# A change to a kernel

A Trainium2 kernel in raw Bass. Each change is traced through the code before it is run; then its result is given, and at the end why.

## The inputs

From the reference program:

~~~python
kernel_name = 'mk_prb_d1_jaxref_r8_18a394'
~~~

The reference program's inputs, by name, type and shape:

~~~text
L0_attn_x: float32 [8, 512, 128]
L0_attn_c_attn_w: float32 [384, 128]
L0_attn_c_attn_b: float32 [384]
L0_attn_q2l_w: float32 [32, 8]
L0_attn_q2l_b: float32 [32]
L0_attn_kv2l_w: float32 [32, 8]
L0_attn_kv2l_b: float32 [32]
L0_attn_l2o_w: float32 [8, 32]
L0_attn_l2o_b: float32 [8]
L0_attn_wqk_w: float32 [32, 32]
L0_attn_wqk_b: float32 [32]
L0_attn_cproj_w: float32 [128, 128]
L0_attn_cproj_b: float32 [128]
L0_ffn_router_w: float32 [7, 128]
L0_ffn_routing_bias: float32 [7]
L0_ffn_sw1: float32 [352, 128]
L0_ffn_sw2: float32 [128, 352]
L0_ffn_sw3: float32 [352, 128]
L0_ffn_ew1: float32 [7, 352, 128]
L0_ffn_ew2: float32 [7, 128, 352]
L0_ffn_ew3: float32 [7, 352, 128]
~~~

## The kernel

This version passes the check below. Parts that the changes do not touch are left out, as marked.

~~~python
import numpy as np
import concourse.bass as bass
from concourse import mybir
from contextlib import ExitStack
F32 = mybir.dt.float32
F32R = mybir.dt.float32r
BF16 = mybir.dt.bfloat16
I32 = mybir.dt.int32
U32 = mybir.dt.uint32
ALU = mybir.AluOpType
ACT = mybir.ActivationFunctionType
AX = mybir.AxisListType
B, T, C = 8, 512, 128
H = 16
HD = C // H
L = 32
I = 352
E = 7
P = 128
N = B * T
NT = N // P
HG = P // L
G_PER_PAIR = H // HG
PAIRS = B // 2
PT = 2 * T
QT = T // P
STEPS = PAIRS * H
GROUPS = STEPS // HG
SLOTS = 5
SBANKS = 3
KROWS = 3 * L
SROWS = KROWS + 2
VW = HD + 1
VB = H + 2
PW = [T - P * j for j in range(QT)]
PCOLS = T + P
IC = [P, P, I - 2 * P]
TC = 512
TT = TC // P
CHUNKS = N // TC
CW = C + 2
YRING = 4
ETILES = NT + E - 1
# ... lines 44 to 50 stand in the diff
def columns(**widths):
    at, out = 0, {}
    for name, w in widths.items():
        out[name] = slice(at, at + w)
        at += w
    return out, at
EARLY, EARLY_W = columns(ident=P, wvr=VB * HD)
FOLD, FOLD_W = columns(oproj=G_PER_PAIR * C, kvT=G_PER_PAIR * C, cprojT=C, cproj_b=C, cbv=C, out_b=1, kvb=1,
                       router_b=E, rank=E, tri=P, ones=P, thresh=NT, tileno=ETABLE, ids=NT)
SHARED, SHARED_W = columns(wq1=2 * C, b1=2, w13s=2 * I, w2s=3 * C)
LATE, LATE_W = columns(cosr=T, sinr=T, mask=T, wqk=P, wqk_b=1, lat_b=4)
def packed(table, width, **parts):
    out = np.zeros((P, width), np.float32)
    for name, where in table.items():
        part = np.asarray(parts[name], np.float32)
        out[:, where] = part.reshape(P, -1)
    return out
def key_tile(b, slot):
    return slot if b == 0 else QT - 1 - slot
def prob_at(b, j):
    return (j if b == 0 else QT - 1 - j), (0 if 2 * PW[j] < PCOLS else PCOLS - PW[j])
def shape_constants():
    inv = (1.0 / np.float32(10000.0) ** (np.arange(0, L, 2, dtype=np.float32) / np.float32(L))).astype(np.float32)
    ang = np.outer(np.arange(T, dtype=np.float32), inv).astype(np.float32)
    cos = np.repeat(np.cos(ang), 2, axis=1).T
    sin = np.repeat(np.sin(ang), 2, axis=1).T
    sign = np.where(np.arange(L) % 2 == 0, -1.0, 1.0)[:, None]
    mask = np.zeros((P, T), np.float32)
    mask[:, T - P:] = np.where(np.arange(P)[None, :] <= np.arange(P)[:, None], 0.0, MASKED)
    r = np.arange(P)
    pad = np.zeros((P, 4, CW), np.float32)
    pad[:, :, C + 1] = N + (4 * r[:, None] + np.arange(4)[None, :]) % (2 * P)
    return {
# ... lines 84 to 87 left out
        "cosr": np.tile(cos, (HG, 1)).astype(np.float32),
        "sinr": np.tile(sin * sign, (HG, 1)).astype(np.float32),
# ... lines 90 to 95 left out
def build(nc, d, out):
    ctx = ExitStack()
    with ctx:
        def keep(name, shape, dt):
            return ctx.enter_context(nc.sbuf_tensor(name, shape, dt))
        def sem(name):
            return ctx.enter_context(nc.semaphore(name))
# ... lines 103 to 108 left out
        dkq = keep("dkq", [P, 4, 2, PT], F32R)
        w13 = dkq[:].rearrange("p k g n -> p (k g n)")[:, 0:E * 2 * I].bitcast(F32).rearrange("p (e i) -> p e i", e=E)
        w13_in, mixed_out = sem("w13_in"), sem("mixed_out")
        attn_stack = ExitStack()
        with attn_stack:
# ... lines 114 to 117 left out
            wl2 = sb("wl2", [KROWS, 4, P], F32R)
            v_all = sb("v_all", [P, NT, VB, VW], F32)
            stk = sb("stk", [KROWS, 2, 2, PT], F32R)
            prologue(nc, d, bank, sem, early, tile_expert, const_row, wout, wl2, v_all, late, stk, dkq, latent, sorted_x, out)
            attention(nc, d, bank, sem, sb, early, late, wout, wl2, v_all, stk, dkq, w13, w13_in, mixed_out, latent, out)
        experts(nc, d, bank, sem, early, w13, w13_in, mixed_out, tile_expert, const_row, sorted_x, out)
def prologue(nc, d, bank, sem, early, tile_expert, const_row, wout, wl2, v_all, late, stk, dkq, latent, sorted_x, out):
    tmp = ExitStack()
    with tmp:
# ... lines 127 to 138 left out
        wl2_raw = sb("wl2_raw", [KROWS, 4, P], F32)
# ... lines 140 to 165 left out
        before, cnt, nt_e, end_e, off_e = (sb(name, [P, E], F32) for name in ("before", "cnt", "nt_e", "end_e",
                                                                             "off_e"))
        tot = pr
        tk1, tk2, tq1, tq2 = (dkq[:, kind, 1, :].bitcast(F32) for kind in range(4))
# ... lines 170 to 181 left out
        cosr, sinr, wqk = late[:, LATE["cosr"]], late[:, LATE["sinr"]], late[:, LATE["wqk"]]
        wqk_b, lat_b = late[:, LATE["wqk_b"]], late[:, LATE["lat_b"]]
# ... lines 184 to 215 left out
        def groups_of(s):
            return [j for j, ts in enumerate(VGROUPS) if ts[-1] // TT == ORDER[s]]
        PIECES = [(k, f, ab) for k in (1, 0) for f in range(2) for ab in range(2)]
# ... lines 219 to 221 left out
        with nc.Block() as block:
            @block.sync
            def _(sp):
                for s, i in enumerate(ORDER):
                    if s >= XRING:
                        sp.wait_ge(xn_ready, TT * (s - XRING + 1))
                        sp.wait_ge(stats_ready, s - XRING + 1)
                    sp.dma_start(x[:, i % XRING, :, :], X3[:, TT * i:TT * (i + 1), :]).then_inc(x_in[i], 16)
                    if s == XRING - 1:
                        sp.dma_start(shared[:], d["shared"]).then_inc(shared_in, 16)
                sp.dma_start(wl2_raw[:], d["wl2"]).then_inc(wl2_in, 16)
                sp.dma_start(late[:], d["late"]).then_inc(late_in, 16)
                def store_base(c):
                    sp.wait_ge(so_added, c + 1)
                    sp.dma_start(out[TC * c:TC * (c + 1), :].rearrange("(t p) c -> p t c", p=P),
                                 x[:, c % XRING, :, :]).then_inc(base_out[c % XRING], 16)
                def reload(c):
                    sp.wait_ge(base_out[c % XRING], 16)
                    sp.dma_start(x[:, c % XRING, :, :], X3[:, TT * c:TT * (c + 1), :]).then_inc(x_again[c % XRING], 16)
                for c in range(CHUNKS):
                    cols = slice(TC * c, TC * (c + 1))
                    sp.wait_ge(qk_high, 2 * c + 2)
                    sp.wait_ge(qk_low, 2 * c + 2)
                    if c == 2:
                        sp.wait_ge(latent_out, 64)
                    for hl, tile in enumerate((qkH, qkL)):
                        sp.dma_start(latent[hl, :, :, cols].rearrange("k c n -> c k n"), tile[:].bitcast(F32)
                                     ).then_inc(latent_out, 16)
                    if c == 2:
                        for G in range(2):
                            for r, hl in enumerate((0, 0, 1)):
                                sp.dma_start(stk[L * r:L * (r + 1), G, :, :].bitcast(F32),
                                             latent[hl, :, L * G:L * (G + 1), 0:PT].rearrange("k i n -> i k n")
# ... lines 255 to 260 left out
                sp.wait_ge(latent_out, 32 * CHUNKS)
                for i in range(XRING):
                    sp.wait_ge(base_out[i], 32)
                sp.wait_ge(late_in, 16)
                sp.wait_ge(stk_set, 96)
            @block.gpsimd
            def _(pool):
# ... lines 268 to 282 left out
                def add_halves(t1, t2, f, used, added):
                    half = slice(T * f, T * (f + 1))
                    pool.wait_ge(fb_used, used)
                    nc.gpsimd.tensor_tensor(t1[:, half], t1[:, half], t2[:, half], ALU.add).then_inc(added, 1)
                def low_half(kind, full, high, f, ready, low):
                    half = slice(T * f, T * (f + 1))
                    pool.wait_ge(ready, f + 1)
                    nc.gpsimd.tensor_tensor(dkq[:, kind, 0, half], full[:, half], dkq[:, high, 0, half].bitcast(F32),
# ... lines 291 to 301 left out
                add_halves(tq1, tq2, 0, 6, q0_added)
                low_half(KL, tk1, KH, 0, k0_high, k0_low)
                scatter(3)
                add_halves(tq1, tq2, 1, 8, q0_added)
                low_half(KL, tk1, KH, 1, k0_high, k0_low)
                scatter(5)
                low_half(QL, tq2, QH, 0, q0_full, q0_low)
                scatter(5)
                low_half(QL, tq2, QH, 1, q0_full, q0_low)
# ... lines 311 to 314 left out
            def _(act):
                act.dma_start(early[:], d["early"]).then_inc(early_in, 16)
                act.dma_start(fold[:], d["fold"]).then_inc(fold_in, 16)
                def root(s):
                    act.wait_ge(var_ready, s + 1)
                    cols = slice(TT * ORDER[s], TT * (ORDER[s] + 1))
                    nc.scalar.activation(sd[:, cols], sd[:, cols], ACT.Sqrt).then_inc(sd_ready, 1)
                def normalise(s):
                    act.wait_ge(rstd_ready, s + 1)
                    for t in range(TT * ORDER[s], TT * (ORDER[s] + 1)):
                        nc.scalar.activation(xn[:, t, 0:C], x[:, ORDER[s] % XRING, t % TT, :], ACT.Identity,
                                             bias=shift[:, t:t + 1], scale=rstd[:, t:t + 1]).then_inc(xn_ready, 1)
# ... lines 327 to 329 left out
                def copy_values(j):
# ... lines 331 to 333 left out
                    rows = v_all[:, ts[0]:ts[-1] + 1, :, :].rearrange("p t b w -> p (t b) w")
                    nc.scalar.copy(rows[:, :, 0:HD], VBK[j % 2][:, 0:len(ts) * VB * HD].rearrange("p (a w) -> p a w", w=HD)
# ... lines 336 to 342 left out
                for s in range(CHUNKS):
# ... lines 344 to 357 left out
                    if s == 6:
                        act.wait_ge(wl2_in, 16)
                        nc.scalar.copy(wl2[:], wl2_raw[:]).then_inc(wl_high, 1)
                for j in groups_of(CHUNKS - 1):
                    copy_values(j)
                def latent_high(c):
                    if c:
                        act.wait_ge(latent_out, 32 * c)
                    for k in range(2):
                        act.wait_ge(qk_ready, 2 * c + k + 1)
                        nc.scalar.activation(qkH[:, k, :], QB[k][:], ACT.Identity, bias=b1[:, k:k + 1]
                                             ).then_inc(qk_high, 1)
                def key_high(f):
                    half = slice(T * f, T * (f + 1))
                    act.wait_ge(k0_added, f + 1)
                    nc.scalar.copy(dkq[:, KH, 0, half], tk1[:, half]).then_inc(k0_high, 1)
                def query_high(f):
                    half = slice(T * f, T * (f + 1))
                    act.wait_ge(q0_ready, f + 1)
                    nc.scalar.activation(dkq[:, QH, 0, half], FB[:], ACT.Identity, bias=wqk_b).then_inc(q0_high, 1)
                    nc.scalar.activation(tq2[:, half], FB[:], ACT.Identity, bias=wqk_b).then_inc(q0_full, 1)
# ... lines 379 to 400 left out
            def _(pe):
# ... lines 402 to 408 left out
                def values(s):
                    for j in groups_of(s):
# ... lines 411 to 413 left out
                        for k, t in enumerate(VGROUPS[j]):
# ... lines 415 to 460 left out
                def shared_hidden(c, k):
# ... lines 462 to 464 left out
                    for half in range(2):
                        cols = slice(half * I + P * k, half * I + P * k + IC[k])
# ... lines 467 to 469 left out
                def project(c, place):
                    if (c, place) not in PROJECT:
                        return
                    n = PROJECT[c, place]
                    k, f, ab = PIECES[n]
                    if n == 0:
                        pe.wait_ge(stk_set, 96)
                        pe.wait_ge(wl_low, 1)
                        pe.wait_ge(pos_ready, 1)
                    else:
                        pe.wait_ge(fb_used, n)
                    nc.tensor.matmul(FB[:], wl2[:, 2 * k + ab, :], stk[:, 0, k, T * f:T * (f + 1)], start=True, stop=True
                                     ).then_inc(fb_ready, 1)
                def query_product(f):
# ... lines 484 to 487 left out
                    nc.tensor.matmul(FB[:], wqk, tq1[:, T * f:T * (f + 1)], start=True, stop=True).then_inc(q0_ready, 1)
# ... lines 489 to 508 left out
                for c in range(CHUNKS):
                    pe.wait_ge(xc_low, c + 1)
                    latents(c)
                    project(c, 0)
# ... lines 513 to 517 left out
                    project(c, 1)
                    shared_hidden(c, 1)
                    shared_hidden(c, 2)
                    project(c, 2)
# ... lines 522 to 528 left out
            def _(dve):
# ... lines 530 to 542 left out
                def inverse(s):
                    cols = slice(TT * ORDER[s], TT * (ORDER[s] + 1))
# ... lines 545 to 575 left out
                nc.vector.tensor_tensor(wl2[L:2 * L, :, :], wl2_raw[L:2 * L, :, :], wl2[L:2 * L, :, :].bitcast(F32),
# ... lines 577 to 582 left out
                def clip_logits():
                    dve.wait_ge(v_copied, len(VGROUPS))
                    chain(nc.vector.tensor_tensor(lg[:], v_all[:, :, H, 0:E].rearrange("p t e -> p e t"),
                                                  router_b.unsqueeze(2).to_broadcast([P, E, NT]), ALU.add))
# ... lines 587 to 591 left out
                def best_probability():
                    chain(nc.vector.tensor_reduce(pm[:], pr[:].rearrange("p e t -> p t e"), AX.X, ALU.max))
                    chain(nc.vector.tensor_tensor(oh[:], pr[:], pm[:].unsqueeze(1).to_broadcast([P, E, NT]),
                                                  ALU.is_equal))
                def first_best():
                    chain(nc.vector.tensor_tensor(oh[:], oh[:], rank.unsqueeze(2).to_broadcast([P, E, NT]), ALU.mult))
                    chain(nc.vector.tensor_reduce(ms[:], oh[:].rearrange("p e t -> p t e"), AX.X, ALU.max))
                def one_hot():
                    nc.vector.tensor_tensor(oh[:], oh[:], ms[:].unsqueeze(1).to_broadcast([P, E, NT]),
# ... lines 601 to 617 left out
                def count_tiles():
# ... lines 619 to 621 left out
                    chain(nc.vector.tensor_tensor(lg[:], cnt[:].unsqueeze(2).to_broadcast([P, E, NT]),
                                                  thresh.unsqueeze(1).to_broadcast([P, E, NT]), ALU.is_gt))
# ... lines 624 to 633 left out
                def slot_of_expert():
                    chain(nc.vector.tensor_tensor(cum[:], cum[:], off_e[:].unsqueeze(2).to_broadcast([P, E, NT]),
# ... lines 636 to 641 left out
                def tiles_of_experts():
                    chain(nc.vector.tensor_tensor(ge[:], tileno.unsqueeze(2).to_broadcast([P, ETABLE, E]),
                                                  end_e[:].unsqueeze(1).to_broadcast([P, ETABLE, E]), ALU.is_ge))
# ... lines 645 to 690 left out
                def rope(c, place):
                    if (c, place) not in PROJECT:
                        return
                    n = PROJECT[c, place]
                    k, f, ab = PIECES[n]
                    half = slice(T * f, T * (f + 1))
                    if n == 0:
                        dve.wait_ge(late_in, 16)
                    dve.wait_ge(fb_ready, n + 1)
                    nc.vector.scalar_tensor_tensor(((tq1, tq2), (tk1, tk2))[k][ab][:, half], FB[:],
                                                   lat_b[:, 2 * k + ab:2 * k + ab + 1], (cosr, sinr)[ab],
                                                   ALU.add, ALU.mult).then_inc(fb_used, 1)
# ... lines 703 to 713 left out
                for c in range(CHUNKS):
# ... lines 715 to 717 left out
                    rope(c, 0)
                    route(c, 0)
                    shared_gate(c, 0)
                    rope(c, 1)
                    route(c, 1)
                    shared_gate(c, 1)
                    route(c, 2)
                    shared_gate(c, 2)
                    rope(c, 2)
                    route(c, 3)
                    if c:
                        shared_add(c - 1)
                shared_add(CHUNKS - 1)
def attention(nc, d, bank, sem, sb, early, late, wout, wl2, v_all, stk, dkq, w13, w13_in, mixed_out, latent, out):
    KQ = sb("KQ", [P, 2, SLOTS, PT], F32R)
    tk1 = sb("tk1", [P, PT], F32)
    tk2 = sb("tk2", [P, PT], F32)
    tq1 = sb("tq1", [P, PT], F32)
    tq2 = sb("tq2", [P, PT], F32)
    prob = sb("prob", [P, 4, QT, PCOLS], F32)
    ysb = sb("ysb", [P, T], F32)
    yn = sb("yn", [P, 2, 2 * QT, C], F32)
    yT = sb("yT", [C, QT * P], F32)
    xres = sb("xres", [P, 2 * QT, C], F32)
    scratch = sb("scratch", [P, 2, T], BF16)
    mx = sb("mx", [P, 2, 2 * QT], F32)
    mxT = sb("mxT", [2 * QT, 2, 2, P], F32R)
    rz = sb("rz", [P, 2 * QT, 2], F32)
    ident = early[:, EARLY["ident"]]
    cosr, sinr, mask = late[:, LATE["cosr"]], late[:, LATE["sinr"]], late[:, LATE["mask"]]
    wqk, wqk_b, lat_b = late[:, LATE["wqk"]], late[:, LATE["wqk_b"]], late[:, LATE["lat_b"]]
    S = bank[0:SBANKS]
# ... lines 750 to 756 stand in the diff
    wq_ready, qh_ready, qf_ready, ql_ready = sem("wq_ready"), sem("qh_ready"), sem("qf_ready"), sem("ql_ready")
    filled = [sem(f"filled{i}") for i in range(SLOTS)]
    mx_in = [sem(f"mx_in{i}") for i in range(2)]
    s_ready, s_max = sem("s_ready"), sem("s_max")
    mxT_ready, mxT_high, mxT_copied = sem("mxT_ready"), sem("mxT_high"), sem("mxT_copied")
    st_ready, exp_done, cut_done, pv_done = sem("st_ready"), sem("exp_done"), sem("cut_done"), sem("pv_done")
    y_copied, z_ready, rz_ready, z_used = sem("y_copied"), sem("z_ready"), sem("rz_ready"), sem("z_used")
# ... lines 764 to 770 stand in the diff
    def latent_product(n):
        if n % 2 == 0 and (n + 8) % HG == 0 and live((n + 8) // HG):
            return (n + 8) // HG, 0
        if n % 2 == 0 and (n + 6) % HG == 0 and live((n + 6) // HG):
            return (n + 6) // HG, 1
        return None, None
    def turn_part(n):
        pair, part = (n - 20) // H, (n - 20) % H
        return (pair, part // 2) if 0 <= pair < PAIRS - 1 and part in (0, 2) else (None, None)
    def out_part(n):
        return turn_part(n - 1)
    def row_sums(n):
        pair = (n - 5) // 2
        return pair if n % 2 == 1 and 0 <= pair < STEPS // 2 else None
    def values_of(n):
        pair = n // 2 - 1
        return pair if 0 <= pair < STEPS // 2 else None
# ... lines 788 to 793 stand in the diff
                    sp.wait_ge(mxT_copied, m + 1)
                    for hl in range(2):
                        sp.dma_start(KQ[KROWS + hl:KROWS + hl + 1, 1, m % SLOTS, :].bitcast(F32),
# ... lines 797 to 813 stand in the diff
            for half in range(2):
                sp.wait_ge(o_added, 2 * (PAIRS - 1) + half + 1)
                rows = slice(PT * (PAIRS - 1) + T * half, PT * (PAIRS - 1) + T * (half + 1))
                sp.dma_start(out[rows, :].rearrange("(p t) c -> p t c", t=QT),
# ... lines 818 to 825 stand in the diff
                nc.gpsimd.tensor_tensor(tk1[:, half], tk1[:, half], tk2[:, half], ALU.add).then_inc(k_added, 1)
            def add_q(G, f):
                half = slice(T * f, T * (f + 1))
                pool.wait_ge(pa_used, 8 * (G - 1) + 4 + 2 * f + 2)
                nc.gpsimd.tensor_tensor(tq1[:, half], tq1[:, half], tq2[:, half], ALU.add).then_inc(q_added, 1)
            def low_k(G, f):
                half = slice(T * f, T * (f + 1))
                pool.wait_ge(kh_ready, 2 * (G - 1) + f + 1)
                nc.gpsimd.tensor_tensor(dkq[:, KL, G % 2, half], tk1[:, half], dkq[:, KH, G % 2, half].bitcast(F32),
                                        ALU.subtract).then_inc(kl_ready, 1)
            def low_q(G, f):
                half = slice(T * f, T * (f + 1))
                pool.wait_ge(qf_ready, 2 * (G - 1) + f + 1)
                nc.gpsimd.tensor_tensor(dkq[:, QL, G % 2, half], tq2[:, half], dkq[:, QH, G % 2, half].bitcast(F32),
                                        ALU.subtract).then_inc(ql_ready, 1)
            WORK = {(0, -1): (add_q, 1, 1), (0, 1): (low_k, 1, 1), (1, 1): (add_k, 0, 0), (1, 2): (low_q, 1, 0),
                    (2, -1): (low_q, 1, 1), (2, 0): (add_k, 0, 1), (3, -1): (add_q, 0, 0), (3, 2): (low_k, 0, 0)}
            def work(n, slot):
                G, part = chunk(n)
                if (part, slot) in WORK:
# ... lines 846 to 851 stand in the diff
                    if 0 <= n < STEPS:
                        pool.wait_ge(exp_done, 8 * n + 2 * slot + 2)
                        step = min(PW[slot], PCOLS - PW[slot])
                        diag = prob[:, n % 4, slot, 0:2 * step].rearrange("p (b k) -> p b k", b=2)[:, :, 0:P]
                        nc.gpsimd.affine_select(out=diag, in_=diag, compare_op=ALU.is_ge, fill=0.0, base=0,
                                                pattern=[[0, 2], [1, P]], channel_multiplier=-1
                                                ).then_inc(cut_done, 1)
                    work(n, slot)
        @block.scalar
        def _(act):
            def high_k(G, f):
                half = slice(T * f, T * (f + 1))
                act.wait_ge(k_added, 2 * (G - 1) + f + 1)
                if G >= 2 and f == 0:
# ... lines 866 to 871 stand in the diff
                    act.wait_ge(pa_ready, 8 * (G - 2))
# ... lines 873 to 878 stand in the diff
                    load_latents(G + 1, part)
                if n % H == 8 and 0 <= n - H < STEPS:
                    pair = n // H - 1
                    act.wait_ge(o_added, 2 * pair + 2)
                    act.dma_start(out[PT * pair:PT * (pair + 1), :].rearrange("(f p t) c -> p f (t c)", f=2, t=QT),
                                 xres[:].rearrange("p (f t) c -> p f (t c)", f=2)).then_inc(mixed_out, 16)
                if n % H == 9 and 0 <= n < STEPS:
                    pair = n // H
                    if pair:
                        act.wait_ge(mixed_out, 16 * pair)
                    act.dma_start(xres[:].rearrange("p (f t) c -> p f (t c)", f=2), out[PT * pair:PT * (pair + 1), :].rearrange("(f p t) c -> p f (t c)", f=2, t=QT)
                                 ).then_inc(xres_in, 16)
                wG, wf = latent_product(n)
                for i in range(8):
                    if 0 <= n < STEPS:
                        if i == 0 and n >= 4:
                            act.wait_ge(pv_done, n // 2 - 1)
                        b = i % 2
                        j = key_tile(b, i // 2)
                        cell, at = prob_at(b, j)
                        act.wait_ge(st_ready, 8 * n + i + 1)
                        lo, q0 = P * j, min(P * j, T - 2 * P)
                        nc.scalar.activation(prob[:, n % 4, cell, at:at + PW[j]], ST[i % 2][:, lo - q0:T - q0],
                                             ACT.Exp, scale=SCALE).then_inc(exp_done, 1)
                    m = n + 1
                    if i == 0 and 0 <= m < STEPS:
                        act.wait_ge(mxT_ready, m + 1)
                        if m >= 2:
                            act.wait_ge(mx_in[m % 2], 32 * (m // 2))
                        nc.scalar.copy(mxT[:, m % 2, 0, :], MXT).then_inc(mxT_high, 1)
                    pair = values_of(n)
                    if i == 7 and n % 2 == 1 and pair is not None:
                        act.wait_ge(pv_done, pair + 1)
                        if pair:
                            act.wait_ge(z_ready, pair)
                        nc.scalar.copy(ysb[:], Y[:]).then_inc(y_copied, 1)
                    pair, f = turn_part(n)
                    if i == 3 and pair is not None:
                        act.wait_ge(ynT_ready, 2 * pair + f + 1)
                        if 2 * pair + f:
                            act.wait_ge(out_ready, 2 * pair + f)
                        nc.scalar.copy(yT[:], M[:]).then_inc(ynT_copied, 1)
# ... lines 921 to 933 stand in the diff
                    act.wait_ge(out_ready, 2 * (PAIRS - 1))
                    act.wait_ge(kl_ready, 2 * GROUPS - 2)
                nc.scalar.copy((yT, tk1)[half][:, 0:T], (PA, ST[0])[half][:]).then_inc(ynT_copied, 1)
        @block.tensor
        def _(pe):
            issued = {"mx": 0, "z": 0, "yt": 0, "o": 0, "wq": 0}
            def m_free():
                for key, s in (("mx", mxT_copied), ("z", z_used), ("yt", ynT_copied), ("o", o_added),
                               ("wq", qf_ready)):
                    if issued[key]:
                        pe.wait_ge(s, issued[key])
            def value_round(pair, j, first, final):
                batches, head = 2 * pair // H, 2 * pair % H
                if first:
                    if pair:
                        pe.wait_ge(y_copied, pair)
                    else:
                        pe.wait_ge(y_clear, 1)
                    pe.wait_ge(cut_done, 8 * pair + 8)
                c0 = T - PW[j]
                for b in range(2):
                    cell, at = prob_at(b, j)
                    for hp in range(2):
                        q = 2 * b + hp
                        last = nc.tensor.matmul(Y[L * q:L * q + VW, c0:T],
                                                v_all[:, 2 * QT * batches + QT * b + j, head + hp, :],
                                                prob[:, (2 * pair + hp) % 4, cell, at:at + PW[j]],
                                                start=first, stop=final, skip_group_check=True)
                if final:
                    last.then_inc(pv_done, 1)
            def project(G, part, ab):
                f = part % 2
                kd = 2 - 2 * (part // 2) + ab
# ... lines 967 to 976 stand in the diff
                    if 0 <= n + 2 < STEPS:
                        m = n + 2
                        for b in range(2):
                            q = QT - 1 - key_tile(b, slot)
                            w = max(P * (q + 1), 2 * P)
                            k = 8 * m + 2 * slot + b
                            if slot == 0 and b == 0:
                                pe.wait_ge(filled[m % SLOTS], 48 * (m // SLOTS + 1))
                            if k >= SBANKS:
                                pe.wait_ge(s_max, k - SBANKS + 1)
                            nc.tensor.matmul(S[k % SBANKS][:, 0:w],
                                             KQ[0:KROWS, 1, m % SLOTS, T * b + P * q:T * b + P * (q + 1)],
                                             KQ[0:KROWS, 0, m % SLOTS, T * b:T * b + w],
                                             start=True, stop=True).then_inc(s_ready, 1)
                    if 0 <= n < STEPS:
                        for b in range(2):
                            j = key_tile(b, slot)
# ... lines 994 to 1000 stand in the diff
                                pe.wait_ge(exp_done, k - 1)
                            nc.tensor.matmul(ST[b][:, 0:T - q0],
                                             KQ[0:SROWS, 0, n % SLOTS, T * b + P * j:T * b + P * (j + 1)],
                                             KQ[0:SROWS, 1, n % SLOTS, T * b + q0:T * (b + 1)],
                                             start=True, stop=True).then_inc(st_ready, 1)
                    m = n + 1
                    if slot == 0 and 0 <= m < STEPS:
                        pe.wait_ge(s_max, 8 * m + 8)
                        m_free()
                        nc.tensor.transpose(MXT, mx[:, m % 2, :], ident).then_inc(mxT_ready, 1)
                        issued["mx"] += 1
                    if slot in (1, 3) and live(G):
                        project(G, part, (1, 3).index(slot))
                    pair, f = turn_part(n)
                    if slot == 1 and pair is not None:
                        m_free()
                        for t in range(QT):
                            last = nc.tensor.transpose(M[:, P * t:P * (t + 1)], yn[:, pair % 2, QT * f + t, :], ident)
                        last.then_inc(ynT_ready, 1)
# ... lines 1020 to 1030 stand in the diff
                        m_free()
                        Z = M[:].rearrange("p (b q c) -> p q b c", b=2, q=QT)
                        for q in range(QT):
                            last = nc.tensor.transpose(Z[:, q], ysb[:, P * q:P * (q + 1)], ident)
                        last.then_inc(z_ready, 1)
                        issued["z"] += 1
                    pair, f = out_part(n)
                    if slot == 3 and pair is not None:
                        m_free()
                        for t in range(QT):
                            last = nc.tensor.matmul(M[:, C * t:C * (t + 1)], yT[:, t:T:QT], wout[:],
                                                    start=True, stop=True, skip_group_check=True)
                        last.then_inc(out_ready, 1)
                        issued["o"] += 1
                    pair = values_of(n)
                    if (n % 2, slot) == (0, 1) and pair is not None:
                        value_round(pair, 2, True, False)
                    if (n % 2, slot) == (0, 3) and pair is not None:
                        value_round(pair, 3, False, False)
                    if (n % 2, slot) == (1, 0) and pair is not None:
                        value_round(pair, 1, False, False)
                    if (n % 2, slot) == (1, 2) and pair is not None:
                        value_round(pair, 0, False, True)
            pe.wait_ge(z_used, STEPS // 2)
            pe.wait_ge(pa_used, 8 * GROUPS - 8)
            pe.wait_ge(exp_done, 8 * STEPS)
            pe.wait_ge(s_max, 8 * STEPS)
            for half in range(2):
                for t in range(QT):
                    last = nc.tensor.transpose((PA, ST[0])[half][:, P * t:P * (t + 1)],
                                               yn[:, (PAIRS - 1) % 2, QT * half + t, :], ident)
                last.then_inc(ynT_ready, 1)
            for half in range(2):
                pe.wait_ge(ynT_copied, 2 * (PAIRS - 1) + half + 1)
                for t in range(QT):
                    last = nc.tensor.matmul(S[half][:, C * t:C * (t + 1)], (yT, tk1)[half][:, t:T:QT],
                                            wout[:], start=True, stop=True, skip_group_check=True)
# ... lines 1068 to 1073 stand in the diff
                half = slice(T * f, T * (f + 1))
                t1, t2 = ((tk1, tk2), (tq1, tq2))[part // 2]
                kd = 2 - 2 * (part // 2) + ab
                if G > 1 and part // 2 == 0 and ab == 0:
                    dve.wait_ge(kl_ready, 2 * (G - 2) + f + 1)
                if G > 1 and part // 2 == 1 and ab == 0:
# ... lines 1080 to 1087 stand in the diff
                    if 0 <= n + 2 < STEPS:
                        m = n + 2
                        b = i % 2
                        q = QT - 1 - key_tile(b, i // 2)
                        w = P * (q + 1)
                        k = 8 * m + i
                        dve.wait_ge(s_ready, k + 1)
                        if k >= 2:
                            dve.wait_ge(s_max, k - 1)
                        if i == 0 and m >= 2:
                            dve.wait_ge(mxT_ready, m - 1)
                        nc.vector.tensor_tensor_reduce(scratch[:, i % 2, 0:w], S[k % SBANKS][:, 0:w], mask[:, T - w:T],
                                                       1.0, MASKED, ALU.add, ALU.max,
                                                       mx[:, m % 2, QT * b + q:QT * b + q + 1]
                                                       ).then_inc(s_max, 1)
                    m = n + 1
                    if i == 1 and 0 <= m < STEPS:
                        dve.wait_ge(mxT_high, m + 1)
                        nc.vector.tensor_tensor(mxT[:, m % 2, 1, :], MXT, mxT[:, m % 2, 0, :].bitcast(F32),
                                                ALU.subtract).then_inc(mxT_copied, 1)
                    pair, f = out_part(n)
                    if i == 7 and pair is not None:
                        dve.wait_ge(out_ready, 2 * pair + f + 1)
                        dve.wait_ge(xres_in, 16 * (pair + 1))
                        rows = xres[:, QT * f:QT * (f + 1), :].rearrange("p t c -> p (t c)")
                        nc.vector.tensor_tensor(rows, rows, M[:], ALU.add).then_inc(o_added, 1)
                    if i in (5, 7) and live(G):
                        rope(G, part, i // 7)
                    pair = row_sums(n)
                    if i == 5 and pair is not None:
                        Z = M[:].rearrange("p (t h c) -> p t h c", t=2 * QT, h=2)
                        dve.wait_ge(z_ready, pair + 1)
# ... lines 1120 to 1125 left out
                        nc.vector.tensor_tensor(o, Z[:, :, :, 0:HD], rz[:].unsqueeze(3).to_broadcast([P, 2 * QT, 2, HD]),
                                                ALU.mult).then_inc(z_used, 1)
            dve.wait_ge(xres_in, 16 * PAIRS)
            for half in range(2):
                dve.wait_ge(out_ready, 2 * (PAIRS - 1) + half + 1)
                rows = xres[:, QT * half:QT * (half + 1), :].rearrange("p t c -> p (t c)")
                nc.vector.tensor_tensor(rows, rows, S[half][:], ALU.add).then_inc(o_added, 1)
def experts(nc, d, bank, sem, early, w13, w13_in, mixed_out, tile_expert, const_row, sorted_x, out):
    tmp = ExitStack()
    with tmp:
# ... lines 1136 to 1163 left out
        with nc.Block() as block:
            @block.sync
            def _(sp):
                for i in range(XL):
                    sp.dma_start(xs[:, XW * i:XW * (i + 1), :], xs_rows[:, XW * i:XW * (i + 1), :]
                                 ).then_inc(xs_in[i], 16)
                    if i == 0:
                        sp.dma_start(w2[:], d["w2"]).then_inc(w2_in, 16)
# ... lines 1172 to 1207 left out
            def _(pe):
# ... lines 1209 to 1226 left out
                for t in range(ETILES + 2):
                    if t < ETILES:
# ... lines 1229 to 1232 left out
                        for half in range(2):
                            cols = slice(I * half, I * (half + 1))
# ... lines 1235 to 1312 left out
def kernel(L0_attn_x, L0_attn_c_attn_w, L0_attn_c_attn_b, L0_attn_q2l_w, L0_attn_q2l_b, L0_attn_kv2l_w,
# ... lines 1314 to 1319 left out
    swap = np.arange(L) ^ 1
    q2l, kv2l, l2o, wqk = a(L0_attn_q2l_w), a(L0_attn_kv2l_w), a(L0_attn_l2o_w), a(L0_attn_wqk_w)
    q2lb, kv2lb = a(L0_attn_q2l_b), a(L0_attn_kv2l_b)
    cw, cb = a(L0_attn_c_attn_w), a(L0_attn_c_attn_b)
    kinds = np.stack([block_diagonal(w.T, HG) for w in (q2l, q2l[swap], kv2l, kv2l[swap])], axis=1)
# ... lines 1325 to 1336 left out
    arrays = {
        "x": a(L0_attn_x).reshape(N, C),
        "early": packed(EARLY, EARLY_W, ident=k["ident"], wvr=wvr),
        "fold": packed(FOLD, FOLD_W, oproj=oproj, kvT=kvT, cprojT=a(L0_attn_cproj_w).T,
                       cproj_b=np.broadcast_to(a(L0_attn_cproj_b), (P, C)),
                       cbv=np.broadcast_to(cb[2 * C:, None], (C, P)), out_b=np.tile(a(L0_attn_l2o_b), H),
                       kvb=np.tile(kv2lb, HG), router_b=np.broadcast_to(a(L0_ffn_routing_bias), (P, E)),
# ... lines 1344 to 1347 left out
        "late": packed(LATE, LATE_W, cosr=k["cosr"], sinr=k["sinr"], mask=k["mask"],
                       wqk=block_diagonal(wqk.T, HG), wqk_b=np.tile(a(L0_attn_wqk_b), HG),
                       lat_b=np.stack([np.tile(z, HG) for z in (q2lb, q2lb[swap], kv2lb, kv2lb[swap])], axis=1)),
        "wl2": np.tile(kinds, (3, 1, 1)),
# ... lines 1352 to 1363 left out
~~~

## The check

Each version is built for the chip and then run in the instruction-level simulator with its race detector on. The run must end, and the outputs must be finite and agree with the reference within bounds. A version can fail by a data race, a semaphore race, a deadlock, NaN or inf, wrong values, a read of memory that it has not written, or a refusal by the build. The simulator fills memory that was never written with NaN and refuses most reads of bytes that still belong to an earlier tile.

## Change 1, to the kernel above

~~~diff
--- before.py
+++ after.py
@@ -44,7 +44,7 @@
 ETABLE = ETILES + 2
 MASKED = -3.0e38
 SCALE = float(L) ** -0.5
-FIRST, LAST = -7, STEPS + 4
+FIRST, LAST = -3, STEPS + 4
 KH, KL, QH, QL = range(4)
 XRING = 4
 ORDER = list(range(XRING, CHUNKS)) + list(range(XRING))
@@ -750,7 +750,9 @@
     ST = bank[SBANKS:SBANKS + 2]
     Y, PA, M = bank[5], bank[6], bank[7]
     MXT = M[0:2 * QT, 0:P]
-    y_clear, ones_set = sem("y_clear"), sem("ones_set")
+    def projected(G, part, ab):
+        return PA if G > 1 else (PA, ST[0], ST[1])[(2 * part + ab) % 3]
+    y_clear, minus_set, ones_set = sem("y_clear"), sem("minus_set"), sem("ones_set")
     stk_in = [sem(f"stk_in{i}") for i in range(2)]
     pa_ready, pa_used = sem("pa_ready"), sem("pa_used")
     k_added, q_added, kh_ready, kl_ready = sem("k_added"), sem("q_added"), sem("kh_ready"), sem("kl_ready")
@@ -764,7 +766,7 @@
     ynT_ready, ynT_copied, out_ready, o_added = sem("ynT_ready"), sem("ynT_copied"), sem("out_ready"), sem("o_added")
     xres_in = sem("xres_in")
     def chunk(n):
-        k = n - FIRST
+        k = n + 7
         return 1 + k // HG, k % HG
     def live(G):
         return 1 <= G < GROUPS
@@ -788,6 +790,19 @@
     with nc.Block() as block:
         @block.sync
         def _(sp):
+            def fill(m):
+                g, h, slot = m // HG, m % HG, m % SLOTS
+                if h == 0 and g:
+                    sp.wait_ge(kl_ready, 2 * g)
+                    sp.wait_ge(qh_ready, 2 * g)
+                    sp.wait_ge(ql_ready, 2 * g)
+                if m >= SLOTS:
+                    sp.wait_ge(st_ready, 8 * (m - SLOTS) + 8)
+                rows = slice(L * h, L * (h + 1))
+                for r, parts in enumerate((slice(KH, QH + 1, 2), slice(KH, QL + 1, 3), slice(KL, QH + 1))):
+                    sp.dma_start(KQ[L * r:L * (r + 1), :, slot, :].bitcast(F32),
+                                 dkq[rows, parts, g % 2, :].bitcast(F32)).then_inc(filled[slot], 16)
+            fill(0)
             for n in range(FIRST, LAST):
                 m = n + 1
                 if 0 <= m < STEPS:
@@ -797,17 +812,7 @@
                                      mxT[:, m % 2, hl, :].bitcast(F32)).then_inc(mx_in[m % 2], 16)
                 m = n + 4
                 if 0 <= m < STEPS:
-                    g, h, slot = m // HG, m % HG, m % SLOTS
-                    if h == 0 and g:
-                        sp.wait_ge(kl_ready, 2 * g)
-                        sp.wait_ge(qh_ready, 2 * g)
-                        sp.wait_ge(ql_ready, 2 * g)
-                    if m >= SLOTS:
-                        sp.wait_ge(st_ready, 8 * (m - SLOTS) + 8)
-                    rows = slice(L * h, L * (h + 1))
-                    for r, parts in enumerate((slice(KH, QH + 1, 2), slice(KH, QL + 1, 3), slice(KL, QH + 1))):
-                        sp.dma_start(KQ[L * r:L * (r + 1), :, slot, :].bitcast(F32),
-                                     dkq[rows, parts, g % 2, :].bitcast(F32)).then_inc(filled[slot], 16)
+                    fill(m)
             for m in range(STEPS - HG, STEPS):
                 sp.wait_ge(filled[m % SLOTS], 48 * (m // SLOTS + 1))
             sp.dma_start(w13, d["w13"]).then_inc(w13_in, 16)
@@ -818,8 +823,6 @@
                              xres[:, QT * half:QT * (half + 1), :]).then_inc(mixed_out, 16)
         @block.gpsimd
         def _(pool):
-            nc.gpsimd.memset(KQ[KROWS:P, 0, :, :].bitcast(F32), -1.0).then_inc(ones_set, 1)
-            pool.wait_ge(ones_set, 1)
             def add_k(G, f):
                 half = slice(T * f, T * (f + 1))
                 pool.wait_ge(pa_used, 8 * (G - 1) + 2 * f + 2)
@@ -846,6 +849,10 @@
                     op, back, f = WORK[part, slot]
                     if live(G - back):
                         op(G - back, f)
+            for f in range(2):
+                add_k(1, f)
+            low_k(1, 0)
+            add_q(1, 0)
             for n in range(FIRST, LAST):
                 work(n, -1)
                 for slot in range(QT):
@@ -866,6 +873,13 @@
                     for m in range(HG * (G - 2), HG * (G - 1)):
                         act.wait_ge(filled[m % SLOTS], 48 * (m // SLOTS + 1))
                 nc.scalar.copy(dkq[:, KH, G % 2, half], tk1[:, half]).then_inc(kh_ready, 1)
+            def high_q(G, f):
+                half = slice(T * f, T * (f + 1))
+                act.wait_ge(wq_ready, 2 * (G - 1) + f + 1)
+                nc.scalar.activation(dkq[:, QH, G % 2, half], M[:], ACT.Identity, bias=wqk_b).then_inc(qh_ready, 1)
+            def full_q(G, f):
+                half = slice(T * f, T * (f + 1))
+                nc.scalar.activation(tq2[:, half], M[:], ACT.Identity, bias=wqk_b).then_inc(qf_ready, 1)
             def load_latents(G, r):
                 pair, g = G // G_PER_PAIR, G % G_PER_PAIR
                 if G >= 3 and r == 0:
@@ -873,6 +887,16 @@
                 act.dma_start(stk[L * r:L * (r + 1), G % 2, :, :].bitcast(F32),
                              latent[(0, 0, 1)[r], :, L * g:L * (g + 1), PT * pair:PT * (pair + 1)
                                     ].rearrange("k i n -> i k n")).then_inc(stk_in[G % 2], 16)
+            act.wait_ge(minus_set, 1)
+            act.dma_start(KQ[KROWS:SROWS, 0, :, :].bitcast(F32).rearrange("h s (a n) -> h (s a) n", n=T),
+                          ysb[0:SROWS - KROWS, :].unsqueeze(1).to_broadcast([SROWS - KROWS, SLOTS * PT // T, T])
+                          ).then_inc(ones_set, 16)
+            for r in range(3):
+                load_latents(2, r)
+            for f in range(2):
+                high_k(1, f)
+            high_q(1, 0)
+            full_q(1, 0)
             for n in range(FIRST, LAST):
                 G, part = chunk(n)
                 if part < 3 and live(G + 1):
@@ -921,13 +945,9 @@
                     if part == 3 and i in (3, 6) and live(G):
                         high_k(G, (3, 6).index(i))
                     if wG is not None and i == 5:
-                        half = slice(T * wf, T * (wf + 1))
-                        act.wait_ge(wq_ready, 2 * (wG - 1) + wf + 1)
-                        nc.scalar.activation(dkq[:, QH, wG % 2, half], M[:], ACT.Identity, bias=wqk_b
-                                             ).then_inc(qh_ready, 1)
+                        high_q(wG, wf)
                     if wG is not None and i == 6:
-                        half = slice(T * wf, T * (wf + 1))
-                        nc.scalar.activation(tq2[:, half], M[:], ACT.Identity, bias=wqk_b).then_inc(qf_ready, 1)
+                        full_q(wG, wf)
             for half in range(2):
                 act.wait_ge(ynT_ready, 2 * (PAIRS - 1) + half + 1)
                 if half == 0:
@@ -967,10 +987,21 @@
                 use = 8 * (G - 1) + 2 * part + ab
                 if part == 0 and ab == 0 and G >= 2:
                     pe.wait_ge(stk_in[G % 2], 48 * (G // 2))
-                if use:
+                if G >= 2:
                     pe.wait_ge(pa_used, use)
-                nc.tensor.matmul(PA[:], wl2[:, kd, :], stk[:, G % 2, 1 - part // 2, T * f:T * (f + 1)], start=True,
+                elif use >= 3:
+                    pe.wait_ge(pa_used, use - 2)
+                nc.tensor.matmul(projected(G, part, ab)[:], wl2[:, kd, :], stk[:, G % 2, 1 - part // 2, T * f:T * (f + 1)], start=True,
                                  stop=True).then_inc(pa_ready, 1)
+            def latent_scores(G, f):
+                pe.wait_ge(q_added, 2 * (G - 1) + f + 1)
+                m_free()
+                nc.tensor.matmul(M[:], wqk, tq1[:, T * f:T * (f + 1)], start=True, stop=True).then_inc(wq_ready, 1)
+                issued["wq"] += 1
+            for part in range(4):
+                for ab in range(2):
+                    project(1, part, ab)
+            latent_scores(1, 0)
             for n in range(FIRST, LAST):
                 G, part = chunk(n)
                 for slot in range(QT):
@@ -994,7 +1025,7 @@
                             q0 = min(P * j, T - 2 * P)
                             k = 8 * n + 2 * slot + b
                             if n == 0 and slot == 0 and b == 0:
-                                pe.wait_ge(ones_set, 1)
+                                pe.wait_ge(ones_set, 16)
                             if slot == 0 and b == 0:
                                 pe.wait_ge(mx_in[n % 2], 32 * (n // 2 + 1))
                             if k >= 2:
@@ -1020,11 +1051,7 @@
                         issued["yt"] += 1
                     wG, wf = latent_product(n)
                     if slot == 2 and wG is not None:
-                        pe.wait_ge(q_added, 2 * (wG - 1) + wf + 1)
-                        m_free()
-                        nc.tensor.matmul(M[:], wqk, tq1[:, T * wf:T * (wf + 1)], start=True, stop=True
-                                         ).then_inc(wq_ready, 1)
-                        issued["wq"] += 1
+                        latent_scores(wG, wf)
                     pair = row_sums(n)
                     if slot == 1 and pair is not None:
                         pe.wait_ge(y_copied, pair + 1)
@@ -1068,6 +1095,7 @@
                 last.then_inc(out_ready, 1)
         @block.vector
         def _(dve):
+            nc.vector.memset(ysb[0:SROWS - KROWS, :], -1.0).then_inc(minus_set, 1)
             nc.vector.memset(Y[:], 0.0).then_inc(y_clear, 1)
             def rope(G, part, ab):
                 f = part % 2
@@ -1080,8 +1108,11 @@
                     dve.wait_ge(wq_ready, 2 * (G - 2) + f + 1)
                     dve.wait_ge(ql_ready, 2 * (G - 2) + f + 1)
                 dve.wait_ge(pa_ready, 8 * (G - 1) + 2 * part + ab + 1)
-                nc.vector.scalar_tensor_tensor((t1, t2)[ab][:, half], PA[:], lat_b[:, kd:kd + 1], (cosr, sinr)[ab],
+                nc.vector.scalar_tensor_tensor((t1, t2)[ab][:, half], projected(G, part, ab)[:], lat_b[:, kd:kd + 1], (cosr, sinr)[ab],
                                                ALU.add, ALU.mult).then_inc(pa_used, 1)
+            for part in range(4):
+                for ab in range(2):
+                    rope(1, part, ab)
             for n in range(FIRST, LAST):
                 G, part = chunk(n)
                 for i in range(8):
~~~

### Trace

1. The hunks in order.
- `FIRST` goes from -7 to -3 for every queue loop.
- `projected` picks PA, ST[0] or ST[1] for group 1. Semaphore `minus_set` is new.
- `chunk` uses `n + 7`.
- sync: `fill(m)` is factored out, and `fill(0)` goes before the loop.
- gpsimd: the memset of KQ rows 96 to 127 goes, and four group-1 operations come before the loop.
- scalar: `high_q` and `full_q` are factored out. A broadcast DMA from `ysb` to KQ rows 96:98 is added, then the group-2 latent loads and group-1 casts.
- tensor: `project` gets new waits and banks, `latent_scores` is factored out, and group 1 is hoisted. The `ones_set` wait becomes 16.
- vector: a memset of `ysb[0:2]`, rope reads `projected`, and eight ropes are hoisted.

2. What did trips n = -7..-4 do? `chunk` gave G = 1, parts 0..3, and still would. n = -3 gives k = 4, so G = 2, part 0, as before. The dropped trips held: projects and ropes of group 1 (8 each), `load_latents(2, 0..2)`, `high_k(1, 0/1)`, `latent_product(-4)` = (1, 0), and the sync fill of m = 0 at n = -4. At n = -6 the second branch gives G = 0, which is not live. Each item appears in the new preambles. (1, 1) stays at n = -2.

3. Pool work. `WORK` for G = 1 with back 0 gives add_k f0, add_k f1, add_q f0 and low_k f0, exactly the four hoisted. With back 1, n = -3 gives add_q(1,1) and low_k(1,1), n = -2 gives low_q(1,0), and n = -1 gives low_q(1,1). `kl_ready` and `q_added` still count in f order. The other dropped conditions (`row_sums`, `values_of`, `turn_part`, n % H == 8 or 9) need n nonnegative or a nonnegative pair, so they lose nothing.

4. Does bank rotation race? Uses 0..7 go PA, ST0, ST1, PA, ST0, ST1, PA, ST0. Use 3 waits `pa_used` >= 1, which is rope 0, the previous reader of PA. Use 5 waits 3, which is rope 2, the ST1 reader. Use 7 waits 5, which is rope 4, the ST0 reader. The general wait `use - 2` names the reader of use - 3. Rope use u waits `pa_ready` u + 1 and evaluates the same `projected`. PE writing one bank while DVE reads another is legal: the Trainium skill's PSUM page makes collisions a matter of bank and quadrant.

5. Who protects ST from rope 7 when step 0 begins? The ST matmuls k = 0 and 1 at n = 0 have no `exp_done` wait, since `k >= 2` is false. But `project(2, 0, 0)` at n = -3, slot 1, has use = 8 and runs `pe.wait_ge(pa_used, use)`, so PE has seen all eight ropes. That line closes it. Each matmul has `start=True`, so stale written-bits do not matter.

6. Do the eight hoisted ropes overwrite each other's outputs? Parts 0 and 1 write halves 0 and 1 of tk1/tk2, and parts 2 and 3 write halves 0 and 1 of tq1/tq2. All are distinct. `full_q(1, 0)` writes tq2 half 0. Its reader add_q(1,0) comes first through `q_added` 1, the PE product, `wq_ready` 1, then `high_q` on the same queue. The group-2 rope of tk half 0 waits `kl_ready` 1, and half 1 at n = -2 waits 2, both after the tk reads.

7. A cycle among the preambles? DVE needs only `pa_ready`, and PE needs only `pa_used` through the projects. Pool add_k f0 needs `pa_used` 2 and add_k f1 needs 4. low_k(1,0) needs `kh_ready` 1, which ACT gives after `k_added` 1. add_q needs 6. PE `latent_scores` needs `q_added` 1, and ACT `high_q` needs `wq_ready` 1. ACT's first wait, `minus_set`, comes from DVE's first instruction. No cycle: every need points to something earlier. The first `m_free` finds every count 0. At n = -2 it waits `qf_ready` 1, given by the hoisted `full_q`. At n = -1 the mx transpose waits `qf_ready` 2, given at n = -2, i = 6.

8. The constant -1 rows. Rows 98..127 of KQ index 0 are no longer written. Does anything read them? Score matmuls use `KQ[0:KROWS, ...]` and ST matmuls use `KQ[0:SROWS, ...]` with SROWS = 98, so rows 96 and 97 suffice. The destination `[2, 5, 1024]` becomes `[2, 10, 512]`, and s and a merge since the strides are 1024 and 512. The source `[2, 512]` is broadcast to `[2, 10, 512]`, since 5 * 1024 / 512 = 10. Both sides are F32, so there is no cast on an HWDGE queue. The Trainium skill's DMA page allows a source to repeat, and each destination element is named once.

9. Ordering of that DMA. DVE memset, `minus_set` 1, ACT wait, DMA, `ones_set` 16. PE at n = 0 runs `pe.wait_ge(ones_set, 16)` before the first ST matmul. It is the only DMA on that semaphore, so 16 means landed. Fills write rows 0..95 and `mx_in` DMAs write index 1, so nothing overlaps.

10. Is `ysb` overwritten while the DMA reads it? The scalar copy to `ysb` first comes at n = 3, i = 7, after `act.wait_ge(pv_done, pair + 1)`. The value matmul that signals it follows PE's `ones_set` wait, so DMA completion is carried to ACT. Likewise the memset is before the copy through `minus_set`.

11. Latents and fills. `load_latents(2, r)` writes stk index 0, last read in the prologue block, while hoisted PE projects read index 1. At n = -3, `load_latents(3, 0)` waits `pa_ready` 8, so index 1 is free. `fill(0)` reads dkq index 0 and `high_k(1, f)` writes index 1. Fills run m = 1 at n = -3, then 2, 3, 4 with group 1's waits at m = 4 on 2, all reachable: low_q(1,1) is at n = -1, and its predecessors do not depend on fill 4. `high_k(2, 0)` at n = 0 waits on fills 0..3, already issued.

12. Names and space. `high_q`, `latent_scores` and `projected` are defined before use, and `issued` and `m_free` precede them. No tensor grows. One semaphore is added, and the total cannot be formed because prologue declarations are left out.

13. Weighing. No place failed. The riskiest access is the ST banks borrowed for group 1, closed by `pe.wait_ge(pa_used, use)` at use 8. Next is the DMA read of `ysb`, closed by the `ones_set` and `pv_done` chain. The forecast is a pass, with small doubt left for the semaphore total and left-out lines.

Verdict before the run: it passes the check (chance of passing: 90 in 100).

### Result

The version passed the check. It also gave the right result on a Trainium2 chip.

## Why change 1 passed

A near version failed with a data race:

~~~text
RaceCondition: Serialization hazard (Pool instruction with Q7 core 6 writing SBUF partitions 96-111 then Pool instruction with Q7 core 0 writing SBUF partitions 96-111): the earlier instruction is Pool instruction #65 and engine Pool is only synchronized with Pool instructions through #61 when the current instruction issues; two Q7 cores both reading, or both writing, the same 16 SBUF partitions at the same time can corrupt data and hang the Pool engine (seen on trn2 hardware). Make the Pool engine wait for the earlier instruction's completion before it issues the current one.
Earlier instruction:
[cut]
~~~

From that version to this one:

~~~diff
--- before.py
+++ after.py
@@ -753,5 +753,5 @@
     def projected(G, part, ab):
         return PA if G > 1 else (PA, ST[0], ST[1])[(2 * part + ab) % 3]
-    y_clear, ones_set = sem("y_clear"), sem("ones_set")
+    y_clear, minus_set, ones_set = sem("y_clear"), sem("minus_set"), sem("ones_set")
     stk_in = [sem(f"stk_in{i}") for i in range(2)]
     pa_ready, pa_used = sem("pa_ready"), sem("pa_used")
@@ -856,6 +856,4 @@
             for n in range(FIRST, LAST):
                 work(n, -1)
-                if 0 <= n + 2 < SLOTS:
-                    nc.gpsimd.memset(KQ[KROWS:P, 0, n + 2, :].bitcast(F32), -1.0).then_inc(ones_set, 1)
                 for slot in range(QT):
                     if 0 <= n < STEPS:
@@ -890,4 +888,8 @@
                              latent[(0, 0, 1)[r], :, L * g:L * (g + 1), PT * pair:PT * (pair + 1)
                                     ].rearrange("k i n -> i k n")).then_inc(stk_in[G % 2], 16)
+            act.wait_ge(minus_set, 1)
+            act.dma_start(KQ[KROWS:SROWS, 0, :, :].bitcast(F32).rearrange("h s (a n) -> h (s a) n", n=T),
+                          ysb[0:SROWS - KROWS, :].unsqueeze(1).to_broadcast([SROWS - KROWS, SLOTS * PT // T, T])
+                          ).then_inc(ones_set, 16)
             for r in range(3):
                 load_latents(2, r)
@@ -1023,6 +1025,6 @@
                             q0 = min(P * j, T - 2 * P)
                             k = 8 * n + 2 * slot + b
-                            if n < SLOTS and slot == 0 and b == 0:
-                                pe.wait_ge(ones_set, n + 1)
+                            if n == 0 and slot == 0 and b == 0:
+                                pe.wait_ge(ones_set, 16)
                             if slot == 0 and b == 0:
                                 pe.wait_ge(mx_in[n % 2], 32 * (n // 2 + 1))
@@ -1094,4 +1096,5 @@
         @block.vector
         def _(dve):
+            nc.vector.memset(ysb[0:SROWS - KROWS, :], -1.0).then_inc(minus_set, 1)
             nc.vector.memset(Y[:], 0.0).then_inc(y_clear, 1)
             def rope(G, part, ab):
~~~

The easiest thing to break was how the -1.0 rows of `KQ` get written. The message states the deciding rule: two Q7 cores may not both write the same 16 partitions unless Pool has waited for the earlier instruction. Cores count from an operand's start partition. `KQ[KROWS:P, 0, n + 2, :]` starts at 96, so core 0 writes 96-111. A full-width Pool operation writes 96-111 with core 6.

The near version issued that memset inside the loop, right after `work(n, -1)`, with no wait on the preceding Pool instruction. Its first memset falls at n = -2. The Pool instruction before it is `low_k(1, 1)` from n = -3, so that is the likely #65, though the message does not name the pair.

The original kernel issued its memset first in the block, then `pool.wait_ge(ones_set, 1)`.

This version has no Pool memset of `KQ`. `nc.vector.memset(ysb[0:SROWS - KROWS, :], -1.0)` writes the source, and `act.dma_start(KQ[KROWS:SROWS, 0, :, :]` spreads it. The printed Pool operations (`tk1[:, half]`, `dkq[:, KL, ...]`, `prob[:, ...]`) all start at partition 0, so each core keeps its own partitions. `pe.wait_ge(ones_set, 16)` orders the DMA before its first reader.

The trace in hindsight. The forecast was right. Steps 8 to 10 carry the new row write: two rows suffice, the broadcast has 5 * 1024 / 512 = 10 copies, and `ones_set` 16 orders it. Steps 4 and 5 close the borrowed banks: uses 3, 5 and 7 wait 1, 3 and 5, and use 8 waits 8. 

One risk was left open. Step 1 notes the memset going but omits `pool.wait_ge(ones_set, 1)`. No step asks whether the remaining Pool operations start at one partition, which is the near version's fault.

Step 12 rested on left-out declarations for the semaphore total; the successful build settles that.

To carry over. When a Pool memset on a slice starting above partition 0 is moved or its wait removed, work out which Q7 core serves each 16 partitions, counted from each operand's start, for it and its Pool neighbours.
